# Graph convolution and graph attention layers with batch and layer normalisation

A Trainium2 kernel in raw Bass, and a series of changes to it. Each change is traced through the code, then its result is given.

Each engine runs its own instruction queue inside one block, and semaphores alone order the engines. The batch of 32 is handled as Q = 16 pairs, two pairs (s = 0, 1) per trip of loops with IT = 8 trips. TensorE writes the eight PSUM banks, ScalarE and VectorE copy or normalise them into SBUF buffers that are mostly indexed by s and reused each trip, and GpSimd prepares operands and raises variances to a power. Layer norms share lnst, lnag, lnv and lnr, and each has its own six semaphores for input, statistics, aggregate, root, reciprocal root and completion.

## The inputs

The reference program's inputs, by name, type and shape:

~~~text
x: float32 [32, 256, 128]
adj: float32 [256, 256]
L0_gnn_W1: float32 [256, 128]
L0_gnn_b1: float32 [256]
L0_gnn_g1: float32 [256]
L0_gnn_be1: float32 [256]
L0_gnn_W2: float32 [128, 256]
L0_gnn_b2: float32 [128]
L0_gnn_g2: float32 [128]
L0_gnn_be2: float32 [128]
L1_gnn_W_lin: float32 [128, 128]
L1_gnn_W_val: float32 [128, 128]
L1_gnn_a: float32 [4, 32]
L1_gnn_W_out: float32 [128, 128]
L1_gnn_src: int32 [256]
L1_gnn_dst: int32 [256]
L2_gnn_W1: float32 [128, 256]
L2_gnn_W2: float32 [256, 512]
L2_gnn_W3: float32 [512, 128]
L3_gnn_W: float32 [128, 128]
L3_gnn_a: float32 [256, 1]
~~~

## The kernel

This version passes the check below. Parts that the changes do not touch are left out, as marked.

~~~python
from contextlib import ExitStack
import concourse.bass as bass
from concourse import mybir
F32 = mybir.dt.float32
F32R = mybir.dt.float32r
I32 = mybir.dt.int32
ALU = mybir.AluOpType
ACT = mybir.ActivationFunctionType
AX_X = mybir.AxisListType.X
P = 128
B, N, D = 32, 256, 128
T = N // P
E = 256
ET = E // P
HEADS = 4
DH = D // HEADS
H0 = 256
H2A, H2B = 256, 512
GA, GB = H2A // P, H2B // P
Q = B // 2
IT = Q // 2
W = 2 * N
BN_EPS = 1e-5
LN_EPS = 1e-5
LOG_EPS = 1e-8
SLOPE = 0.2
BIG = 1e30
def build(nc, x, adj, adj_t, w1_t, w2_t, bn_cols, wv_t, wq_t, a_head, wo_t, src,
          dst, edge_cols, l2w1, l2w2, l2w3, l3w, l3a, l3w_t, out):
    ctx = ExitStack()
    with ctx:
        def sb(name, shape, dt=F32, scope=ctx):
            return scope.enter_context(nc.sbuf_tensor(name, shape, dt))
        def sem(name):
            return ctx.enter_context(nc.semaphore(name))
        def hilo(name, shape, scope=ctx):
            return sb(name + "_hi", shape, F32R, scope), sb(name + "_lo", shape, F32R, scope)
        psum = ctx.enter_context(nc.psum_tensor("psum", [P, 8, 512], F32))
        def bank(k, n=1):
            return psum[:, k:k + n, :]
        def vq_bank(s):
            return bank(2 + 2 * s, 2).rearrange("p t (j c) -> p t j c", j=2)
# ... lines 43 to 82 left out
        edges_ranked, edges_sorted, sorted_out = sem("edges_ranked"), sem("edges_sorted"), sem("sorted_out")
        sel_ready, adj_dst_done, adj_dst_out = sem("sel_ready"), sem("adj_dst_done"), sem("adj_dst_out")
        picked, a_edge_done, log_ready = sem("picked"), sem("a_edge_done"), sem("log_ready")
        weights_split, wgt_ready, wa2_ready = sem("weights_split"), sem("wgt_ready"), sem("wa2_ready")
        bst1 = sb("bst1", [P, H0 // P, Q, 6])
        bst2 = sb("bst2", [P, Q, 6])
        bagg = sb("bagg", [P, 3, 2])
        bco = sb("bco", [P, 4, 3])
        xin = sb("xin", [P, 2, T, 2, D])
        aggt = sb("aggt", [P, 2, W])
        x_in = [sem("x_in0"), sem("x_in1")]
        agg_done, agg_out = sem("agg_done"), sem("agg_out")
        h_done, h_out = sem("h_done"), sem("h_out")
        h_stat, bn1_ready = sem("h_stat"), sem("bn1_ready")
        relu_ready, o_done, o_out = sem("relu_ready"), sem("o_done"), sem("o_out")
        o_stat, bn2_ready = sem("o_stat"), sem("bn2_ready")
        bn_chain, bn_var, bn_root = sem("bn_chain"), sem("bn_var"), sem("bn_root")
        def wait_apart(dve, signal, value):
            if not isinstance(value, int):
                value = dve.snap(value)
            dve.wait_ge(dc, 1)
            dve.wait_ge(signal, value)
        def ln_sems(tag):
            return [sem(f"ln_{tag}_{k}") for k in ("y", "stats", "aggr", "root", "rstd", "done")]
        lnst = sb("lnst", [P, 2, 4, 6])
        lnag = sb("lnag", [P, 2, 4, 2])
        lnr = sb("lnr", [P, 2, 4])
        lnv = sb("lnv", [P, 2, 4])
        eps = sb("eps", [P, 1])
        log_eps = sb("log_eps", [P, 1])
        mhalf = sb("mhalf", [P, 8])
        def ln_stats(dve, y, p, sems):
            y_ok, stats, aggr = sems[:3]
            wait_apart(dve, y_ok, 2 * p + 2)
            for s in range(2):
                for k in range(4):
                    i = dve.bn_stats(lnst[:, s, k, :], y(s, k // 2, k % 2))
            i.then_inc(stats, 2)
            wait_apart(dve, stats, 2 * p + 2)
            for s in range(2):
                for k in range(4):
                    i = dve.bn_aggr(lnag[:, s, k, :], lnst[:, s, k, :])
            i.then_inc(aggr, 1)
        def ln_root(act, p, sems):
            act.wait_ge(sems[2], p + 1)
            act.activation(lnv[:].rearrange("p s k -> p (s k)"), lnag[:].rearrange("p s k c -> p (s k) c")[:, :, 1],
                           ACT.Sqrt, bias=eps[:]).then_inc(sems[3], 1)
        def var_eps(dve, p, sems):
            dve.wait_ge(sems[2], p + 1)
            dve.tensor_scalar(lnv[:].rearrange("p s k -> p (s k)"), lnag[:].rearrange("p s k c -> p (s k) c")[:, :, 1],
                              LN_EPS, None, ALU.add).then_inc(sems[3], 1)
        def ln_rstd(dve, p, sems):
            dve.wait_ge(sems[3], p + 1)
            dve.reciprocal(lnr[:], lnv[:]).then_inc(sems[4], 1)
        def ln_apply(dve, y, dst_of, p, s, sems):
            dve.wait_ge(sems[4], p + 1)
            for k in range(4):
                i = dve.tensor_scalar(dst_of(k // 2, k % 2), y(s, k // 2, k % 2), lnag[:, s, k, 0:1],
                                      lnr[:, s, k:k + 1], ALU.subtract, ALU.mult)
            i.then_inc(sems[5], 1)
        def three(pe, o, lhs, rhs, start, stop):
            pe.matmul(o, lhs[0], rhs[0], start=start, stop=False)
            pe.matmul(o, lhs[0], rhs[1], start=False, stop=False)
            return pe.matmul(o, lhs[1], rhs[0], start=False, stop=stop)
# ... lines 147 to 152 left out
        g_done, z_ready, l_ready, e_done = sem("g_done"), sem("z_ready"), sem("l_ready"), sem("e_done")
        ve_done, ve_out = sem("ve_done"), sem("ve_out")
        x_in2 = [sem("x_again0"), sem("x_again1")]
        sm = sem("softmax_chain")
        sm_exp, sm_t1, sm_t2 = sem("softmax_exp"), sem("scores_turned"), sem("attn_turned")
        wv_ready, y1_done, y1_out, o1_done = sem("wv_ready"), sem("y1_done"), sem("y1_out"), sem("o1_done")
        ln1 = ln_sems("1")
        xs_hi, xs_lo = sem("xs_hi"), sem("xs_lo")
        pt_done, pt_hi, pt_lo = sem("pt_done"), sem("pt_hi"), sem("pt_lo")
# ... lines 162 to 167 left out
        x3t_ready, x3r_ready, t3_done, xt3_out = sem("x3t_ready"), sem("x3r_ready"), sem("t3_done"), sem("xt3_out")
        s2_done, s1_out, tm_done, m_step = sem("s2_done"), sem("s1_out"), sem("tm_done"), sem("m_step")
        zt_ready, lk_ready, ex_ready = sem("zt_ready"), sem("lk_ready"), sem("ex_ready")
        exr_done, ext_out = sem("ex_turned"), sem("ext_out")
        ax_done, ax_out, o3_done, r_step = sem("ax_done"), sem("ax_out"), sem("o3_done"), sem("r_step")
        ln3 = ln_sems("3")
        stored = [sem("stored0"), sem("stored1")]
        x_nat = x.rearrange("b (t n) d -> n t b d", n=P)
# ... lines 176 to 246 left out
        SMALL = 4
        block = ctx.enter_context(nc.Block())
        @block.sync
        def _(sp):
            sp.dma_start(adj_sb[:], adj.rearrange("(t p) m -> p t m", p=P)).then_inc(s_adj, 16)
            sp.dma_start(adjt_sb[:], adj_t.rearrange("(t p) m -> p t m", p=P)).then_inc(s_adj, 16)
            def load_x(s, q, to):
                sp.dma_start(xin[:, s, 0, :, :], x_nat[:, 0, bass.ds(2 * q, 2), :]).then_inc(to[s], 16)
                sp.dma_start(xin[:, s, 1, :, :], x_nat[:, 1, bass.ds(2 * q, 2), :]).then_inc(to[s], 16)
            load_x(0, 0, x_in)
            load_x(1, 1, x_in)
            sp.dma_start(w1t[:], w1_t).then_inc(s_small, 16)
            sp.dma_start(w2t[:], w2_t.rearrange("(k p) o -> p k o", p=P)).then_inc(s_small, 16)
            sp.dma_start(bnp[:], bn_cols).then_inc(s_small, 16)
            sp.dma_start(l3a_s[:], l3a).then_inc(s_small, 16)
            for k, v in enumerate((src, dst)):
                sp.dma_start(edge_i[:, k, :], v.partition_broadcast(P)).then_inc(s_edge, 16)
            sp.dma_start(ecol_i[:].rearrange("p a t -> p (a t)"), edge_cols).then_inc(s_edge, 16)
            with sp.Fori(1, IT) as p:
                for s in range(2):
                    sp.wait_ge(agg_done, 2 * p + s - 1)
                    load_x(s, 2 * p + s, x_in)
            sp.wait_ge(agg_done, Q)
            load_x(0, 0, x_in2)
            load_x(1, 1, x_in2)
            with sp.Fori(1, IT) as p:
                for s in range(2):
                    sp.wait_ge(ln0[0], 2 * p + s - 1)
                    load_x(s, 2 * p + s, x_in2)
            with sp.Fori(0, IT) as p:
                for s in range(2):
                    sp.wait_ge(ln3[5], 2 * p + s + 1)
                    for t in range(T):
                        sp.dma_start(out_nat[:, t, bass.ds(4 * p + 2 * s, 2), :], ob[:, s, t, :, :]).then_inc(stored[s], 16)
            for s in range(2):
                sp.wait_ge(stored[s], 32 * IT)
        @block.gpsimd
        def _(pool):
            steps = [0]
            def link(ins):
                steps[0] += 1
                ins.then_inc(pc, 1)
                pool.wait_ge(pc, steps[0])
# ... lines 290 to 360 left out
            def weigh(s, q, first):
                if not first:
                    pool.wait_ge(y1_done, q - 1)
                v = vall[:, :, bass.ds(2 * q, 2), :].rearrange("p t j (h c) -> p t (j h) c", c=DH)
                w = wv[:, s].rearrange("p t j (h c) -> p t (j h) c", c=DH)
                for t in range(ET):
                    a = attn_t[:, t, bass.ds(2 * HEADS * q, 2 * HEADS)].unsqueeze(2).broadcast_to([P, 2 * HEADS, DH])
                    i = pool.tensor_tensor(w[:, t], v[:, t], a, ALU.mult)
                i.then_inc(wv_ready, 1)
            def split_x(s, q, first):
                pool.wait_ge(ln1[5], q + 1)
                if not first:
                    pool.wait_ge(pt_done, q - 1)
                pool.tensor_copy(xs[0][:, s], xn[:, q]).then_inc(xs_hi, 1)
                pool.wait_ge(pz, 1)
                pool.wait_ge(xs_hi, q + 1)
                pool.tensor_tensor(xs[1][:, s], xn[:, q], xs[0][:, s], ALU.subtract).then_inc(xs_lo, 1)
            def power(p, sems):
                pool.wait_ge(sems[3], p + 1)
                pool.tensor_tensor(lnr[:].rearrange("p s k -> p (s k)"), lnv[:].rearrange("p s k -> p (s k)"), mhalf[:],
                                   ALU.pow).then_inc(sems[4], 1)
            pool.wait_ge(ve_out, Q)
            pool.wait_ge(sm, 10)
            weigh(0, 0, True)
# ... lines 385 to 398 left out
            def take_turned(s, q, first):
                pool.wait_ge(ln2[5], q + 1)
                if not first:
                    pool.wait_ge(t3_done, q - 1)
                pool.tensor_copy(x3t[:, s], xn[:, q]).then_inc(x3t_ready, 1)
            def take_values(s, q, first):
                if not first:
                    pool.wait_ge(ax_done, q - 1)
                pool.tensor_copy(x3r[:, s], xn[:, q]).then_inc(x3r_ready, 1)
            for s in range(2):
# ... lines 409 to 431 left out
        def _(dve):
            steps = [0]
            def link(ins):
                steps[0] += 1
                ins.then_inc(dc, 1)
                dve.wait_ge(dc, steps[0])
# ... lines 438 to 481 left out
            def bn_link(ins):
                cs[0] += 1
                ins.then_inc(bn_chain, 1)
                dve.wait_ge(bn_chain, cs[0])
            def coefficients(ks, stats, bias, gamma, beta, turn):
                mean, rstd, scale, shift = (bco[:, c, ks] for c in range(4))
                for n, k in enumerate(range(ks.start, ks.stop)):
                    i = dve.bn_aggr(bagg[:, k, :], stats[n])
                i.then_inc(bn_var, 1)
                dve.wait_ge(bn_var, turn)
                bn_link(dve.tensor_tensor(mean, bagg[:, ks, 0], bias, ALU.add))
                dve.wait_ge(bn_root, turn)
                bn_link(dve.reciprocal(rstd, rstd))
                dve.tensor_tensor(shift, bias, mean, ALU.subtract)
# ... lines 496 to 511 left out
            def y0_of(s, t, j):
                return y0[:, s, t, j, :]
            def sum0(p):
                for s in range(2):
                    q = 2 * p + s
                    dve.wait_ge(t1_done, q + 1)
                    dve.wait_ge(x_in2[s], 32 * (p + 1))
                    dve.tensor_tensor(y0[:, s], bank(s)[:, 0, :].rearrange("p (t j d) -> p t j d", t=T, j=2),
                                      xin[:, s], ALU.add).then_inc(ln0[0], 1)
                ln_stats(dve, y0_of, p, ln0)
            def norm0(p, first):
                ln_rstd(dve, p, ln0)
                for s in range(2):
                    if not first:
                        dve.wait_ge(x1_kept, 2 * p + s - 1)
                        dve.wait_ge(t2_done, 2 * p + s - 1)
                    ln_apply(dve, y0_of, lambda t, j: x1r[:, s, t, j, :], p, s, ln0)
            def x1_low(p):
                for s in range(2):
                    q = 2 * p + s
                    dve.wait_ge(xt_hi, q + 1)
                    dve.tensor_tensor(xt[1][:, s, :], bank(s)[:, 0, :], xt[0][:, s, :], ALU.subtract).then_inc(xt_lo, 1)
            def vq_low(p):
                for s in range(2):
                    q = 2 * p + s
                    dve.wait_ge(vq_hi_ok, q + 1)
                    dve.tensor_tensor(vq[1][:, s], vq_bank(s), vq[0][:, s], ALU.subtract).then_inc(vq_lo_ok, 1)
            def leaky(p):
                for s in range(2):
                    q = 2 * p + s
                    dve.wait_ge(z_ready, q + 1)
                    dve.scalar_tensor_tensor(out=l1[:, s, :], in0=z1[:, s, :], scalar=SLOPE, in1=z1[:, s, :],
                                             op0=ALU.mult, op1=ALU.max).then_inc(l_ready, 1)
# ... lines 545 to 547 left out
            x1_low(0)
            with dve.Fori(0, IT - 1) as p:
                sum0(p + 1)
                vq_low(p)
# ... lines 552 to 557 left out
            def sm_link(ins):
                ss[0] += 1
                ins.then_inc(sm, 1)
                dve.wait_ge(sm, ss[0])
# ... lines 562 to 578 left out
            def add_ln(s, q, done, psum_bank, sems):
                dve.wait_ge(done, q + 1)
                xq = xn[:, q]
                dve.tensor_tensor(xq, bank(psum_bank)[:, 0, :].rearrange("p (t j d) -> p t j d", t=T, j=2), xq,
                                  ALU.add).then_inc(sems[0], 1)
            def row(p):
                return lambda s, t, j: xn[:, 2 * p + s, t, j, :]
            def apply(p, sems):
                for s in range(2):
                    ln_apply(dve, row(p), lambda t, j: row(p)(s, t, j), p, s, sems)
            def norm(p, sems):
                ln_stats(dve, row(p), p, sems)
                ln_rstd(dve, p, sems)
                apply(p, sems)
            def layer1(p, first):
                for s in range(2):
                    add_ln(s, 2 * p + s, o1_done, 2 + s, ln1)
                if not first:
                    apply(p - 1, ln1)
                    wait_apart(dve, ln1[5], 2 * p)
                ln_stats(dve, row(p), p, ln1)
                var_eps(dve, p, ln1)
            layer1(0, True)
            with dve.Fori(1, IT) as p:
                layer1(p, False)
            apply(IT - 1, ln1)
            def layer2(p, first):
                for s in range(2):
                    dve.wait_ge(pt_hi, 2 * p + s + 1)
                    dve.tensor_tensor(pt[1][:, s, :], bank(4 + s)[:, 0, :], pt[0][:, s, :], ALU.subtract).then_inc(pt_lo, 1)
                for s in range(2):
                    dve.wait_ge(h1_hi, 2 * p + s + 1)
                    dve.scalar_tensor_tensor(out=h1[1][:, s].rearrange("p j t f -> p (j t f)"),
                                             in0=bank(2 * s, 2).rearrange("p k c -> p (k c)"), scalar=0.0,
                                             in1=h1[0][:, s].rearrange("p j t f -> p (j t f)"),
                                             op0=ALU.max, op1=ALU.subtract).then_inc(h1_lo, 1)
                for s in range(2):
                    dve.wait_ge(qt_hi, 2 * p + s + 1)
                    dve.tensor_tensor(qt[1][:, s], bank(2 * s, 2), qt[0][:, s], ALU.subtract).then_inc(qt_lo, 1)
                if not first:
                    norm(p - 1, ln2)
                for s in range(2):
                    dve.wait_ge(s3_hi, 2 * p + s + 1)
                    dve.tensor_tensor(s3[1][:, s], bank(s)[:, 0, :].rearrange("p (t j d) -> p t j d", t=T, j=2),
                                      s3[0][:, s], ALU.subtract).then_inc(s3_lo, 1)
                for s in range(2):
                    add_ln(s, 2 * p + s, o2_done, 2 + s, ln2)
            layer2(0, True)
            with dve.Fori(1, IT) as p:
                layer2(p, False)
            norm(IT - 1, ln2)
            def scores3(p):
                for s in range(2):
                    q = 2 * p + s
                    dve.wait_ge(s2_done, q + 1)
                    dve.tensor_copy(s1c[:, s, :], bank(6 + s)[:, 0, 0:4]).then_inc(s1_out, 1)
                    for k in range(4):
                        i = dve.tensor_tensor_reduce(out=tm[:, s, k, :], in0=bank(s)[:, 0, (k % 2) * N:(k % 2 + 1) * N],
                                                     in1=mask[:, k // 2, :], scale=1.0, scalar=-2 * BIG, op0=ALU.add,
                                                     op1=ALU.max, accum_out=m3[:, s, k:k + 1])
                    i.then_inc(tm_done, 1)
                dve.wait_ge(tm_done, 2 * p + 2)
                dve.wait_ge(s1_out, 2 * p + 2)
                dve.tensor_tensor(zm[:, 0], m3[:], s1c[:], ALU.add).then_inc(m_step, 1)
                dve.wait_ge(m_step, 3 * p + 1)
                dve.scalar_tensor_tensor(out=zm[:, 1], in0=zm[:, 0], scalar=SLOPE, in1=zm[:, 0],
                                         op0=ALU.mult, op1=ALU.max).then_inc(m_step, 1)
                dve.wait_ge(m_step, 3 * p + 2)
                dve.tensor_scalar(zm[:, 2], zm[:, 1], -1.0, None, ALU.mult).then_inc(m_step, 1)
            def leaky3(p):
                for s in range(2):
                    dve.wait_ge(zt_ready, 2 * p + s + 1)
                    dve.scalar_tensor_tensor(out=lk[:, s].rearrange("p k n -> p (k n)"),
                                             in0=zt[:, s].rearrange("p k n -> p (k n)"), scalar=SLOPE,
                                             in1=zt[:, s].rearrange("p k n -> p (k n)"),
                                             op0=ALU.mult, op1=ALU.max).then_inc(lk_ready, 1)
            def weights3(p, first):
                if not first:
                    dve.wait_ge(ln3[0], 2 * p)
                dve.wait_ge(ex_ready, 2 * p + 2)
                dve.reciprocal(ri[:], rs[:]).then_inc(r_step, 1)
            def sum3(p, first):
                if not first:
                    dve.wait_ge(ln3[5], 2 * p)
                dve.wait_ge(r_step, p + 1)
                for s in range(2):
                    q = 2 * p + s
                    dve.wait_ge(o3_done, q + 1)
                    for t in range(T):
                        for j in range(2):
                            k = 2 * t + j
                            i = dve.scalar_tensor_tensor(
                                out=y3[:, s, t, j, :], in0=bank(3 + 2 * s)[:, 0, k * D:(k + 1) * D], scalar=ri[:, s, k:k + 1],
                                in1=xn[:, q, t, j, :], op0=ALU.mult, op1=ALU.add)
                    i.then_inc(ln3[0], 1)
            def y3_of(s, t, j):
                return y3[:, s, t, j, :]
            def norm3(p, first):
                for s in range(2):
                    if not first:
                        dve.wait_ge(stored[s], 32 * p)
                    ln_apply(dve, y3_of, lambda t, j: ob[:, s, t, j, :], p, s, ln3)
            dve.wait_ge(o2_done, Q)
            scores3(0)
            leaky3(0)
            weights3(0, True)
            scores3(1)
            leaky3(1)
            sum3(0, True)
            def step3(p, first, last):
                weights3(p, False)
                if not last:
                    scores3(p + 1)
                ln_stats(dve, y3_of, p - 1, ln3)
                var_eps(dve, p - 1, ln3)
                if not last:
                    leaky3(p + 1)
                norm3(p - 1, first)
                sum3(p, False)
            step3(1, True, False)
            with dve.Fori(2, IT - 1) as p:
                step3(p, False, False)
            step3(IT - 1, False, True)
            ln_stats(dve, y3_of, IT - 1, ln3)
            var_eps(dve, IT - 1, ln3)
            norm3(IT - 1, False)
        @block.scalar
        def _(act):
            act.wait_ge(deg_done, 1)
            act.activation(root_bc[:], bank(0)[:, 0, 0:N], ACT.Sqrt)
            act.activation(root[:], bank(1)[:, 0, 0:T], ACT.Sqrt).then_inc(deg_root, 1)
            def pass1(p):
                for s in range(2):
                    q = 2 * p + s
                    act.wait_ge(h_done, q + 1)
                    act.activation(hraw[:, :, q, :], bank(2 + 2 * s, 2), ACT.Copy).then_inc(h_out, 1)
            with act.Fori(0, IT) as p:
                pass1(p)
            act.wait_ge(edges_sorted, 1)
            act.activation(sorted_bc[:], bank(6)[:, 0, :].rearrange("p (a e) -> p a e", a=2), ACT.Copy)
            act.activation(wa[:], bank(7)[:, 0, 4:6], ACT.Copy)
            act.activation(sorted_col[:], bank(7)[:, 0, 0:ET], ACT.Copy).then_inc(sorted_out, 1)
            def bn_sqrt(ks, turn):
                act.wait_ge(bn_var, turn)
                act.activation(bco[:, 1, ks], bagg[:, ks, 1], ACT.Sqrt, bias=eps[:]).then_inc(bn_root, 1)
            bn_sqrt(slice(0, 2), 1)
            act.wait_ge(bn1_ready, 1)
            with act.Fori(0, Q) as q:
                for k in range(H0 // P):
                    i = act.activation(hraw[:, k, q, :], hraw[:, k, q, :], ACT.Relu, bias=bco[:, 3, k:k + 1], scale=bco[:, 2, k:k + 1])
                i.then_inc(relu_ready, 1)
            act.wait_ge(adj_dst_done, 1)
            act.activation(adj_dst[:], bank(6)[:, 0, :].rearrange("p (t e) -> p t e", t=T), ACT.Copy).then_inc(adj_dst_out, 1)
            bn_sqrt(slice(2, 3), 2)
            act.wait_ge(bn2_ready, 1)
            def bn_out(p, first):
                for s in range(2):
                    q = 2 * p + s
                    if not first:
                        act.wait_ge(t1_done, q - 1)
                    act.activation(bnt[:, s, :], oraw[:, q, :], ACT.Identity, bias=bco[:, 3, 2:3], scale=bco[:, 2, 2:3]).then_inc(bnt_ready, 1)
            def x1_high(p):
                for s in range(2):
                    q = 2 * p + s
                    act.wait_ge(t2_done, q + 1)
                    act.activation(xt[0][:, s, :], bank(s)[:, 0, :], ACT.Copy).then_inc(xt_hi, 1)
            def vq_high(p):
                for s in range(2):
                    q = 2 * p + s
                    act.wait_ge(vq_done, q + 1)
                    act.activation(vq[0][:, s], vq_bank(s), ACT.Copy).then_inc(vq_hi_ok, 1)
            def gathered(p):
                for s in range(2):
                    q = 2 * p + s
                    act.wait_ge(g_done, q + 1)
                    act.activation(z1[:, s, :], bank(2 + 2 * s)[:, 0, :], ACT.Copy).then_inc(z_ready, 1)
                for s in range(2):
                    q = 2 * p + s
                    act.wait_ge(ve_done, q + 1)
                    act.activation(vall[:, :, bass.ds(2 * q, 2), :],
                                   bank(3 + 2 * s)[:, 0, :].rearrange("p (t j d) -> p t j d", t=ET, j=2), ACT.Copy).then_inc(ve_out, 1)
            bn_out(0, True)
            ln_root(act, 0, ln0)
            bn_out(1, False)
            x1_high(0)
            with act.Fori(0, IT - 2) as p:
                vq_high(p)
                ln_root(act, p + 1, ln0)
                gathered(p)
                bn_out(p + 2, False)
                x1_high(p + 1)
            vq_high(IT - 2)
            ln_root(act, IT - 1, ln0)
            gathered(IT - 2)
            x1_high(IT - 1)
            vq_high(IT - 1)
            gathered(IT - 1)
            act.wait_ge(a_edge_done, 1)
            act.activation(log_a[:], bank(6)[:, 0, 0:E], ACT.Ln, bias=log_eps[:]).then_inc(log_ready, 1)
            act.wait_ge(sm, 5)
            act.activation(sc[:, 5, :], sc[:, 0, :], ACT.Exp).then_inc(sm_exp, 1)
            with act.Fori(0, IT) as p:
                for s in range(2):
                    q = 2 * p + s
                    act.wait_ge(y1_done, q + 1)
                    act.activation(y1t[:, s, :], bank(s)[:, 0, :], ACT.Copy).then_inc(y1_out, 1)
            def layer2(p, first):
                for s in range(2):
                    act.wait_ge(pt_done, 2 * p + s + 1)
                    act.activation(pt[0][:, s, :], bank(4 + s)[:, 0, :], ACT.Copy).then_inc(pt_hi, 1)
                for s in range(2):
                    act.wait_ge(h1_done, 2 * p + s + 1)
                    act.activation(h1[0][:, s].rearrange("p j t f -> p (j t f)"), bank(2 * s, 2).rearrange("p k c -> p (k c)"),
                                   ACT.Relu).then_inc(h1_hi, 1)
                for s in range(2):
                    act.wait_ge(qt_done, 2 * p + s + 1)
                    act.activation(qt[0][:, s], bank(2 * s, 2), ACT.Copy).then_inc(qt_hi, 1)
                for s in range(2):
                    for g in range(GB):
                        act.wait_ge(h2_done, GB * (2 * p + s) + g + 1)
                        act.activation(h2[:, s, g, :], bank(4 + g)[:, 0, :], ACT.Relu).then_inc(h2_out, 1)
                        if s == 0 and g == 2 and not first:
                            ln_root(act, p - 1, ln2)
                for s in range(2):
                    act.wait_ge(s3_done, 2 * p + s + 1)
                    act.activation(s3[0][:, s], bank(s)[:, 0, :].rearrange("p (t j d) -> p t j d", t=T, j=2),
                                   ACT.Copy).then_inc(s3_hi, 1)
            layer2(0, True)
            with act.Fori(1, IT) as p:
                layer2(p, False)
            ln_root(act, IT - 1, ln2)
            def turned3(p):
                for s in range(2):
                    act.wait_ge(t3_done, 2 * p + s + 1)
                    act.activation(xt3[:, s, :], bank(s)[:, 0, :], ACT.Copy).then_inc(xt3_out, 1)
            def sum_scores(p, s):
                act.wait_ge(tm_done, 2 * p + s + 1)
                act.wait_ge(s1_out, 2 * p + s + 1)
                for k in range(4):
                    i = act.activation(zt[:, s, k, :], tm[:, s, k, :], ACT.Identity, bias=s1c[:, s, k:k + 1])
                i.then_inc(zt_ready, 1)
            def exps(p, s, first):
                act.wait_ge(m_step, 3 * p + 3)
                act.wait_ge(lk_ready, 2 * p + s + 1)
                if not first:
                    act.wait_ge(r_step, p)
                    act.wait_ge(exr_done, 2 * p + s - 1)
                for k in range(4):
                    i = act.activation(ex[:, s, k, :], lk[:, s, k, :], ACT.Exp, bias=zm[:, 2, s, k:k + 1],
                                       accum_out=rs[:, s, k:k + 1])
                i.then_inc(ex_ready, 1)
            def turned_exps(p, s):
                act.wait_ge(exr_done, 2 * p + s + 1)
                act.activation(ext[:, s].rearrange("p j t n -> p (j t n)"),
                               bank(2 + 2 * s, 2).rearrange("p k c -> p (k c)"), ACT.Copy).then_inc(ext_out, 1)
            def attended(p, s):
                act.wait_ge(ax_done, 2 * p + s + 1)
                act.activation(axt[:, s, :], bank(2 + 2 * s)[:, 0, :], ACT.Copy).then_inc(ax_out, 1)
            def step3(p, turn, soft):
                if soft:
                    sum_scores(p + 1, 0)
                turned_exps(p, 0)
                turned_exps(p, 1)
                if soft:
                    sum_scores(p + 1, 1)
                if turn:
                    turned3(p + 2)
                if soft:
                    exps(p + 1, 0, False)
                attended(p, 0)
                if soft:
                    exps(p + 1, 1, False)
                attended(p, 1)
            act.wait_ge(o2_done, Q)
            turned3(0)
            for s in range(2):
                sum_scores(0, s)
            turned3(1)
            for s in range(2):
                exps(0, s, True)
            with act.Fori(0, IT - 2) as p:
                step3(p, True, True)
            step3(IT - 2, False, True)
            step3(IT - 1, False, False)
        @block.tensor
        def _(pe):
            pe.wait_ge(deg_ready, 1)
            for t in range(T):
                pe.matmul(bank(0)[:, 0, 0:N], ones[:], degm[:, t, :], start=(t == 0), stop=(t == T - 1))
            for m in range(T):
                for t in range(T):
                    i = pe.matmul(bank(1)[:, 0, m:m + 1], degm[:, t, m * P:(m + 1) * P], ones[:, 0:1],
                                  start=(t == 0), stop=(t == T - 1))
            i.then_inc(deg_done, 1)
            pe.wait_ge(a_hat_ready, 1)
            def pass1(p, first):
                for s in range(2):
                    pe.wait_ge(x_in[s], 32 * (p + 1))
                    for j in range(2):
                        for t in range(T):
                            i = pe.matmul(bank(s)[:, 0, j * N:(j + 1) * N], xin[:, s, t, j, :], a_hat_t[:, t, :],
                                          start=(t == 0), stop=(t == T - 1))
                    i.then_inc(agg_done, 1)
                for s in range(2):
                    q = 2 * p + s
                    pe.wait_ge(agg_out, q + 1)
                    if not first:
                        pe.wait_ge(h_out, q - 1)
                    for k in range(H0 // P):
                        i = pe.matmul(bank(2 + 2 * s + k)[:, 0, :], w1t[:, k * P:(k + 1) * P], aggt[:, s, :], start=True, stop=True)
                    i.then_inc(h_done, 1)
            pass1(0, True)
            with pe.Fori(1, IT) as p:
                pass1(p, False)
            pe.wait_ge(edges_ranked, 1)
# ... lines 894 to 904 left out
            def pass2(p, first):
                for s in range(2):
                    q = 2 * p + s
                    pe.wait_ge(relu_ready, q + 1)
                    if not first:
                        pe.wait_ge(o_out, q - 1)
                    for k in range(H0 // P):
                        i = pe.matmul(bank(s)[:, 0, :], w2t[:, k, :], hraw[:, k, q, :], start=(k == 0), stop=(k == 1))
                    i.then_inc(o_done, 1)
            pass2(0, True)
            with pe.Fori(1, IT) as p:
                pass2(p, False)
            pe.wait_ge(sel_ready, 1)
# ... lines 918 to 924 left out
            def turn_out(p, first):
                for s in range(2):
                    q = 2 * p + s
                    pe.wait_ge(bnt_ready, q + 1)
                    if not first:
                        pe.wait_ge(xt_lo, q - 1)
                    for t in range(T):
# ... lines 932 to 935 left out
            def turn_x1(p):
                for s in range(2):
                    q = 2 * p + s
                    pe.wait_ge(ln0[5], q + 1)
                    for j in range(2):
                        for t in range(T):
                            k = 2 * j + t
                            i = pe.transpose(bank(s)[:, 0, k * P:(k + 1) * P], x1r[:, s, t, j, :], ident[:])
                    i.then_inc(t2_done, 1)
            def project(p, first):
                for s in range(2):
                    q = 2 * p + s
                    pe.wait_ge(xt_lo, q + 1)
                    if not first:
                        pe.wait_ge(z_ready, q - 1)
                        pe.wait_ge(ve_out, q - 1)
                    for t in range(T):
                        for j in range(2):
# ... lines 954 to 971 left out
            def score(p):
                for s in range(2):
                    q = 2 * p + s
                    pe.wait_ge(l_ready, q + 1)
                    for e in range(ET):
                        for j in range(2):
                            i = pe.matmul(bank(7)[:, 0, bass.ds(e * P + HEADS * (2 * q + j), HEADS)],
                                          l1[:, s, j * E + e * P:j * E + (e + 1) * P], head_a[:], start=True, stop=True)
                    i.then_inc(e_done, 1)
            turn_out(0, True)
            turn_x1(0)
            turn_out(1, False)
            project(0, True)
            gather(0)
            turn_x1(1)
            score(0)
            with pe.Fori(1, IT - 1) as p:
                turn_out(p + 1, False)
                project(p, False)
                gather(p)
                turn_x1(p + 1)
                score(p)
            project(IT - 1, False)
            gather(IT - 1)
            score(IT - 1)
            pe.wait_ge(picked, 1)
            for t in range(T):
                i = pe.matmul(bank(6)[:, 0, 0:E], ones[:], prod[:, t, :], start=(t == 0), stop=(t == T - 1))
            i.then_inc(a_edge_done, 1)
            pe.wait_ge(ve_out, Q)
            pe.wait_ge(sm, 1)
            for t in range(ET):
                i = pe.transpose(bank(5)[:, 0, t * P:(t + 1) * P], esb[:, t, :], ident[:])
            i.then_inc(sm_t1, 1)
            pe.wait_ge(sm, 9)
            for t in range(ET):
                i = pe.transpose(bank(6)[:, 0, t * P:(t + 1) * P], sc[:, 0, t * P:(t + 1) * P], ident[:])
            i.then_inc(sm_t2, 1)
            def layer1b(p, first):
                for s in range(2):
                    q = 2 * p + s
                    pe.wait_ge(wv_ready, q + 1)
                    for j in range(2):
                        for e in range(ET):
                            i = pe.matmul(bank(s)[:, 0, j * N:(j + 1) * N], wv[:, s, e, j, :], sel_src_t[:, e, :],
                                          start=(e == 0), stop=(e == ET - 1))
                    i.then_inc(y1_done, 1)
                for s in range(2):
                    q = 2 * p + s
                    pe.wait_ge(y1_out, q + 1)
                    if not first:
                        pe.wait_ge(ln1[0], q - 1)
                    for t in range(T):
                        for j in range(2):
# ... lines 1026 to 1029 left out
            layer1b(0, True)
            with pe.Fori(1, IT) as p:
                layer1b(p, False)
            pe.wait_ge(wgt_ready, 1)
            def layer2(p, first):
                for s in range(2):
                    q = 2 * p + s
                    pe.wait_ge(xs_lo, q + 1)
                    if not first:
                        pe.wait_ge(h2_out, GB * (2 * p - 1) + s + 1)
                    for j in range(2):
# ... lines 1041 to 1044 left out
                for s in range(2):
                    q = 2 * p + s
                    pe.wait_ge(pt_lo, q + 1)
                    if not first:
                        if s == 0:
                            pe.wait_ge(s3_lo, 2 * p)
# ... lines 1051 to 1102 left out
            def turn3(p, first):
                for s in range(2):
                    q = 2 * p + s
                    pe.wait_ge(x3t_ready, q + 1)
                    if not first:
                        pe.wait_ge(tm_done, q - 1)
                    for j in range(2):
                        for t in range(T):
# ... lines 1111 to 1113 left out
            def scores3(p):
                for s in range(2):
                    q = 2 * p + s
                    pe.wait_ge(xt3_out, q + 1)
                    for t in range(T):
                        for j in range(2):
                            k = 2 * t + j
                            pe.matmul(bank(6 + s)[:, 0, k:k + 1], xt3[:, s, j * N + t * P:j * N + (t + 1) * P], wa[:, 0:1],
                                      start=True, stop=True)
                    pe.matmul(bank(s)[:, 0, :], wa2_bc[:], xt3[:, s, :], start=True, stop=True).then_inc(s2_done, 1)
            def turn_exps(p, first):
                for s in range(2):
                    q = 2 * p + s
                    pe.wait_ge(ex_ready, q + 1)
                    if not first:
                        pe.wait_ge(ax_out, q - 1)
                        pe.wait_ge(ln3[0], q - 1)
                    for j in range(2):
                        for c in range(T):
                            for t in range(T):
                                i = pe.transpose(bank(2 + 2 * s + j)[:, 0, c * N + t * P:c * N + (t + 1) * P],
                                                 ex[:, s, 2 * t + j, c * P:(c + 1) * P], ident[:])
                    i.then_inc(exr_done, 1)
            def attend(p):
                for s in range(2):
                    q = 2 * p + s
                    pe.wait_ge(ext_out, q + 1)
                    pe.wait_ge(x3r_ready, q + 1)
                    for j in range(2):
                        for c in range(T):
                            i = pe.matmul(bank(2 + 2 * s)[:, 0, j * N:(j + 1) * N], x3r[:, s, c, j, :], ext[:, s, j, c, :],
                                          start=(c == 0), stop=(c == T - 1))
                    i.then_inc(ax_done, 1)
            def output3(p):
                for s in range(2):
                    q = 2 * p + s
                    pe.wait_ge(ax_out, q + 1)
                    for t in range(T):
                        for j in range(2):
                            k = 2 * t + j
                            i = pe.matmul(bank(3 + 2 * s)[:, 0, k * D:(k + 1) * D], axt[:, s, j * N + t * P:j * N + (t + 1) * P],
                                          l3w_s[:], start=True, stop=True)
                    i.then_inc(o3_done, 1)
            def step3(p, first, last):
                turn_exps(p, first)
                if not last:
                    turn3(p + 2, False)
                attend(p)
                if not last:
                    scores3(p + 2)
                output3(p)
# ... lines 1165 to 1175 left out
def kernel(**inputs):
# ... lines 1177 to 1194 left out
    aps = {k: nc.dram_tensor("in_" + k, v.shape, mybir.dt.from_np(v.dtype), kind="ExternalInput").ap() for k, v in arrays.items()}
    out = nc.dram_tensor("out_x", (B, N, D), F32, kind="ExternalOutput").ap()
# ... lines 1197 to 1200 left out
~~~

## The check

Each version is built for the chip and then run in the instruction-level simulator with its race detector on. The run must end, and the outputs must be finite and agree with the reference within bounds. A version can fail by a data race (a PSUM bank conflict among them), a semaphore race, a deadlock, NaN or inf, wrong values, a read of memory that it has not written, or a refusal by the build. The simulator fills memory that was never written with NaN and refuses most reads of bytes that still belong to an earlier tile.

## Change 1, to the kernel above

~~~diff
--- before.py
+++ after.py
@@ -98,8 +98,6 @@
         o_stat, bn2_ready = sem("o_stat"), sem("bn2_ready")
         bn_chain, bn_var, bn_root = sem("bn_chain"), sem("bn_var"), sem("bn_root")
         def wait_apart(dve, signal, value):
-            if not isinstance(value, int):
-                value = dve.snap(value)
             dve.wait_ge(dc, 1)
             dve.wait_ge(signal, value)
         def ln_sems(tag):
@@ -595,7 +593,6 @@
                     add_ln(s, 2 * p + s, o1_done, 2 + s, ln1)
                 if not first:
                     apply(p - 1, ln1)
-                    wait_apart(dve, ln1[5], 2 * p)
                 ln_stats(dve, row(p), p, ln1)
                 var_eps(dve, p, ln1)
             layer1(0, True)
~~~

The change removes layer1's wait on ln1[5] between apply(p - 1, ln1) and ln_stats, and has wait_apart pass its value on without dve.snap. Two things are to be checked: whether apply(p - 1, ln1) finishes reading lnag and lnr before bn_aggr and the Pool's power overwrite them, and whether an unsnapped value in wait_apart gives the intended threshold in every Fori iteration.

apply(p - 1, ln1) is eight `dve.tensor_scalar` instructions that read lnag and lnr as scalars. Behind it, ln_stats ends its eight bn_stats with `i.then_inc(stats, 2)` and then runs `wait_apart(dve, stats, 2 * p + 2)`. For p = 1 this needs 4: 2 from p = 0 and 2 from this trip's last bn_stats. The Trainium skill's PSUM page calls VectorE's queue a strict FIFO, so that completion covers the eight reads before bn_aggr writes lnag. power(p) needs ln1[3] at p + 1, which var_eps raises only after `dve.wait_ge(sems[2], p + 1)`, hence after bn_aggr. lnr is written later still.

ln_stats hands wait_apart `2 * p + 2`, an int when p is an int and an arithmetic expression over the loop variable inside Fori. var_eps passes `p + 1` of the same p straight to `dve.wait_ge` in the same body. Neither is a hand-written register that could go stale. Over Fori(1, IT) the thresholds are 4, 6, up to 16, while ln1[0] and stats each rise by 2 per trip, so every wait asks for its own trip's count.

Verdict: it passes the check.

Result: the version passed the check.

## Change 2, on top of change 1

~~~diff
--- before.py
+++ after.py
@@ -654,9 +654,7 @@
                     dve.wait_ge(ln3[0], 2 * p)
                 dve.wait_ge(ex_ready, 2 * p + 2)
                 dve.reciprocal(ri[:], rs[:]).then_inc(r_step, 1)
-            def sum3(p, first):
-                if not first:
-                    dve.wait_ge(ln3[5], 2 * p)
+            def sum3(p):
                 dve.wait_ge(r_step, p + 1)
                 for s in range(2):
                     q = 2 * p + s
@@ -681,7 +679,7 @@
             weights3(0, True)
             scores3(1)
             leaky3(1)
-            sum3(0, True)
+            sum3(0)
             def step3(p, first, last):
                 weights3(p, False)
                 if not last:
@@ -691,7 +689,7 @@
                 if not last:
                     leaky3(p + 1)
                 norm3(p - 1, first)
-                sum3(p, False)
+                sum3(p)
             step3(1, True, False)
             with dve.Fori(2, IT - 1) as p:
                 step3(p, False, False)
~~~

The change removes from sum3 the wait on ln3[5] and the parameter first, and adjusts the calls. Two things are to be checked: whether norm3(p - 1) has finished reading y3 before sum3(p) writes it, and whether norm3(p - 1) has finished reading lnag and lnr before ln_stats(p) and the Pool's power(p) for ln3 overwrite them.

y3 is indexed by s, t and j without p, so norm3(0) reads the slots that sum3(1) writes. In step3(1) VectorE's order is leaky3(2), norm3(0), sum3(1). sum3(1) keeps `dve.wait_ge(r_step, p + 1)`, met by weights3(1) at the head of the step, and `dve.wait_ge(o3_done, q + 1)`, which asks for 3. output3(1) raises that after ax_out 3 from attended(1, 0). On ScalarE attended(1, 0) follows exps(2, 0), which waited for lk_ready 5, the first instruction of leaky3(2). That instruction stands two before norm3(0)'s first read of y3.

Nothing in those waits shows the read complete, so the write of y3 races with it. On a chip seven other VectorE instructions lie between the two, and the Trainium skill's VectorE page found one enough even for a read after a write, so there the data should survive; the simulator's rule is broken all the same.

ln_stats(p) opens by waiting for ln3[0] at 2p + 2, raised by sum3(p)'s last instruction, behind norm3(p - 1) in the FIFO. power(p) follows var_eps(p). lnag and lnr are safe; y3 is not.

Verdict: it fails with a data race.

Result: the version failed with a data race.

~~~text
RaceCondition: Single-core race (core 0)
WRITE(y3) without proper synchronization with prior op READ(y3) which is DVE instruction #977, but this WRITE is only synchronized with DVE instructions through #975.
Prior Instruction I-1358 : DVE TensorScalarPtr wait:S[ln_3_rstd]>=1 out=[dt.float32@ob_set:[[1024, 128], [1, 128]]] in=[dt.float32@y3_set:[[1024, 128], [1, 128]], dt.float32@lnag_set:[[16, 128], [1, 1]], dt.float32@lnr_set:[[8, 128], [1, 1]]] op0=AluOpType.subtract reverse0=False op1=AluOpType.mult reverse1=False apply_transpose=False is_tensor_scalar_addr=False is_scalar_tensor_tensor=False is_tensor_tensor_scan=False negate_second_output=False 
[cut]
~~~

## Change 3, to the kernel above

~~~diff
--- before.py
+++ after.py
@@ -782,6 +782,7 @@
                     q = 2 * p + s
                     act.wait_ge(y1_done, q + 1)
                     act.activation(y1t[:, s, :], bank(s)[:, 0, :], ACT.Copy).then_inc(y1_out, 1)
+                ln_root(act, p, ln1)
             def layer2(p, first):
                 for s in range(2):
                     act.wait_ge(pt_done, 2 * p + s + 1)
@@ -811,55 +812,46 @@
                 for s in range(2):
                     act.wait_ge(t3_done, 2 * p + s + 1)
                     act.activation(xt3[:, s, :], bank(s)[:, 0, :], ACT.Copy).then_inc(xt3_out, 1)
-            def sum_scores(p, s):
-                act.wait_ge(tm_done, 2 * p + s + 1)
-                act.wait_ge(s1_out, 2 * p + s + 1)
-                for k in range(4):
-                    i = act.activation(zt[:, s, k, :], tm[:, s, k, :], ACT.Identity, bias=s1c[:, s, k:k + 1])
-                i.then_inc(zt_ready, 1)
-            def exps(p, s, first):
+            def sum_scores(p):
+                for s in range(2):
+                    act.wait_ge(tm_done, 2 * p + s + 1)
+                    act.wait_ge(s1_out, 2 * p + s + 1)
+                    for k in range(4):
+                        i = act.activation(zt[:, s, k, :], tm[:, s, k, :], ACT.Identity, bias=s1c[:, s, k:k + 1])
+                    i.then_inc(zt_ready, 1)
+            def exps(p, first):
                 act.wait_ge(m_step, 3 * p + 3)
-                act.wait_ge(lk_ready, 2 * p + s + 1)
                 if not first:
                     act.wait_ge(r_step, p)
-                    act.wait_ge(exr_done, 2 * p + s - 1)
-                for k in range(4):
-                    i = act.activation(ex[:, s, k, :], lk[:, s, k, :], ACT.Exp, bias=zm[:, 2, s, k:k + 1],
-                                       accum_out=rs[:, s, k:k + 1])
-                i.then_inc(ex_ready, 1)
-            def turned_exps(p, s):
-                act.wait_ge(exr_done, 2 * p + s + 1)
-                act.activation(ext[:, s].rearrange("p j t n -> p (j t n)"),
-                               bank(2 + 2 * s, 2).rearrange("p k c -> p (k c)"), ACT.Copy).then_inc(ext_out, 1)
-            def attended(p, s):
-                act.wait_ge(ax_done, 2 * p + s + 1)
-                act.activation(axt[:, s, :], bank(2 + 2 * s)[:, 0, :], ACT.Copy).then_inc(ax_out, 1)
-            def step3(p, turn, soft):
-                if soft:
-                    sum_scores(p + 1, 0)
-                turned_exps(p, 0)
-                turned_exps(p, 1)
-                if soft:
-                    sum_scores(p + 1, 1)
-                if turn:
-                    turned3(p + 2)
-                if soft:
-                    exps(p + 1, 0, False)
-                attended(p, 0)
-                if soft:
-                    exps(p + 1, 1, False)
-                attended(p, 1)
+                for s in range(2):
+                    act.wait_ge(lk_ready, 2 * p + s + 1)
+                    if not first:
+                        act.wait_ge(exr_done, 2 * p + s - 1)
+                    for k in range(4):
+                        i = act.activation(ex[:, s, k, :], lk[:, s, k, :], ACT.Exp, bias=zm[:, 2, s, k:k + 1],
+                                           accum_out=rs[:, s, k:k + 1])
+                    i.then_inc(ex_ready, 1)
+            def turned_exps(p):
+                for s in range(2):
+                    act.wait_ge(exr_done, 2 * p + s + 1)
+                    act.activation(ext[:, s].rearrange("p j t n -> p (j t n)"),
+                                   bank(2 + 2 * s, 2).rearrange("p k c -> p (k c)"), ACT.Copy).then_inc(ext_out, 1)
+            def attended(p):
+                for s in range(2):
+                    act.wait_ge(ax_done, 2 * p + s + 1)
+                    act.activation(axt[:, s, :], bank(2 + 2 * s)[:, 0, :], ACT.Copy).then_inc(ax_out, 1)
             act.wait_ge(o2_done, Q)
             turned3(0)
-            for s in range(2):
-                sum_scores(0, s)
-            turned3(1)
-            for s in range(2):
-                exps(0, s, True)
-            with act.Fori(0, IT - 2) as p:
-                step3(p, True, True)
-            step3(IT - 2, False, True)
-            step3(IT - 1, False, False)
+            sum_scores(0)
+            exps(0, True)
+            with act.Fori(0, IT - 1) as p:
+                turned_exps(p)
+                turned3(p + 1)
+                attended(p)
+                sum_scores(p + 1)
+                exps(p + 1, False)
+            turned_exps(IT - 1)
+            attended(IT - 1)
         @block.tensor
         def _(pe):
             pe.wait_ge(deg_ready, 1)
~~~

The change adds ln_root(act, p, ln1) to the scalar engine's y1t loop and reorders its third-layer work, with turned3(p + 1) after turned_exps(p). Two things are to be checked: whether lnv and the count of ln1[3] stay right with both ln_root and var_eps serving ln1, and whether the tensor engine's order can satisfy exr_done before it needs xt3_out for p + 1.

var_eps(0, ln1) on VectorE and the new ln_root(0, ln1) on ScalarE both wait for ln1[2] at 1, both write the whole of lnv, and both add 1 to ln1[3]. The last bn_aggr raises ln1[2]; var_eps is the VectorE instruction after it. ScalarE's wait therefore shows VectorE finished through that bn_aggr and no further, so its write of lnv is unordered against var_eps's write. One stores variance plus epsilon, the other its square root, so a chip is harmed too. ln1[3] also climbs by 2 per trip, so power(1), which needs 2, can be released by trip 0 alone.

TensorE's step3(0) issues scores3(2), which waits for xt3_out 5, ahead of step3(1)'s turn_exps(1). ScalarE now runs turned_exps(1), which waits for exr_done 3, ahead of turned3(2), which would raise xt3_out to 5. Only turn_exps(1) raises exr_done to 3, so the circle closes: this is a second fault, a deadlock. It lies behind `act.wait_ge(o2_done, Q)`, in the third layer, and the race on lnv occurs in the first.

Verdict: it fails with a data race.

Result: the version failed with a data race.

~~~text
RaceCondition: Single-core race (core 0)
WRITE(lnv) without proper synchronization with prior op WRITE(lnv) which is DVE instruction #403, but this WRITE is only synchronized with DVE instructions through #402.
Prior Instruction I-900 : DVE TensorScalarPtr wait:S[ln_1_aggr]>=1 out=[dt.float32@lnv_set:[[8, 128], [1, 8]]] in=[dt.float32@lnag_set+1:[[16, 128], [2, 8]], 0.00001] op0=AluOpType.add reverse0=False op1=AluOpType.bypass reverse1=False apply_transpose=False is_tensor_scalar_addr=False is_scalar_tensor_tensor=False is_tensor_tensor_scan=False negate_second_output=False  update:S[ln_1_root]++1
[cut]
~~~

## Change 4, on top of change 1

~~~diff
--- before.py
+++ after.py
@@ -593,6 +593,7 @@
                     add_ln(s, 2 * p + s, o1_done, 2 + s, ln1)
                 if not first:
                     apply(p - 1, ln1)
+                    wait_apart(dve, ln1[5], 2 * p)
                 ln_stats(dve, row(p), p, ln1)
                 var_eps(dve, p, ln1)
             layer1(0, True)
@@ -654,9 +655,7 @@
                     dve.wait_ge(ln3[0], 2 * p)
                 dve.wait_ge(ex_ready, 2 * p + 2)
                 dve.reciprocal(ri[:], rs[:]).then_inc(r_step, 1)
-            def sum3(p, first):
-                if not first:
-                    dve.wait_ge(ln3[5], 2 * p)
+            def sum3(p):
                 dve.wait_ge(r_step, p + 1)
                 for s in range(2):
                     q = 2 * p + s
@@ -681,7 +680,7 @@
             weights3(0, True)
             scores3(1)
             leaky3(1)
-            sum3(0, True)
+            sum3(0)
             def step3(p, first, last):
                 weights3(p, False)
                 if not last:
@@ -691,7 +690,7 @@
                 if not last:
                     leaky3(p + 1)
                 norm3(p - 1, first)
-                sum3(p, False)
+                sum3(p)
             step3(1, True, False)
             with dve.Fori(2, IT - 1) as p:
                 step3(p, False, False)
~~~

The change puts layer1's wait_apart on ln1[5] back and removes sum3's wait on ln3[5] together with its parameter first. Two things are to be checked: whether lnag and lnr are overwritten for ln3 only after norm3(p - 1) has finished reading them, and whether sum3(p) writes y3 only after norm3(p - 1) has finished reading it.

ln_stats(p) for ln3 opens with `wait_apart(dve, y_ok, 2 * p + 2)`, where y_ok is ln3[0]. sum3 raises ln3[0] once per s, so for p = 1 the 4 comes from sum3(1)'s last instruction, which stands behind norm3(0) on VectorE's strict FIFO queue. bn_aggr therefore writes lnag after norm3(0) has read it. power(1) waits for ln3[3] at 2, raised by var_eps(1) after bn_aggr, so lnr is ordered as well.

norm3(0) reads `y3[:, s, t, j, :]` and sum3(1), next in the queue, writes the same addresses, since no index holds p. sum3(1) now waits for r_step 2 and o3_done 3. weights3(1) raised r_step before norm3(0) was issued. o3_done 3 needs ax_out 3, from attended(1, 0); ScalarE issues that behind exps(2, 0), released by lk_ready 5 from leaky3(2)'s first instruction. Both proofs end ahead of norm3(0), so its first read of y3 is still open when sum3(1) may write there. The race detector refuses this, although seven VectorE instructions between that read and that write should keep the data intact on a chip.

Verdict: it fails with a data race.

Result: the version failed with a data race.

~~~text
RaceCondition: Single-core race (core 0)
WRITE(y3) without proper synchronization with prior op READ(y3) which is DVE instruction #977, but this WRITE is only synchronized with DVE instructions through #975.
Prior Instruction I-1360 : DVE TensorScalarPtr wait:S[ln_3_rstd]>=1 out=[dt.float32@ob_set:[[1024, 128], [1, 128]]] in=[dt.float32@y3_set:[[1024, 128], [1, 128]], dt.float32@lnag_set:[[16, 128], [1, 1]], dt.float32@lnr_set:[[8, 128], [1, 1]]] op0=AluOpType.subtract reverse0=False op1=AluOpType.mult reverse1=False apply_transpose=False is_tensor_scalar_addr=False is_scalar_tensor_tensor=False is_tensor_tensor_scan=False negate_second_output=False 
[cut]
~~~

## Change 5, to the kernel above

~~~diff
--- before.py
+++ after.py
@@ -595,7 +595,6 @@
                     add_ln(s, 2 * p + s, o1_done, 2 + s, ln1)
                 if not first:
                     apply(p - 1, ln1)
-                    wait_apart(dve, ln1[5], 2 * p)
                 ln_stats(dve, row(p), p, ln1)
                 var_eps(dve, p, ln1)
             layer1(0, True)
~~~

The change removes layer1's wait_apart on ln1[5] between apply(p - 1, ln1) and ln_stats, and keeps wait_apart itself as it was. Two things are to be checked: whether apply(p - 1, ln1) has finished reading lnr before the Pool's power(p) writes it, and whether it has finished reading lnag before bn_aggr for p writes it.

lnr is read by the eight `dve.tensor_scalar` instructions of apply(p - 1, ln1). power(p) writes it after `pool.wait_ge(sems[3], p + 1)`. ln1[3] rises by 1 per trip, in var_eps(p), which waits for ln1[2] at p + 1 and stands behind ln_stats(p) and so behind apply(p - 1) on VectorE's strict FIFO queue. The increment fires on var_eps's completion, so GpSimd sees p + 1 only once the eight reads are over. lnv is safe too: apply(p - 1) itself waits for ln1[4] at p, raised when power(p - 1) has finished reading lnv, and var_eps(p) comes later.

lnag is read by the same eight instructions and written by bn_aggr for p. Between them are eight bn_stats, the last carrying `i.then_inc(stats, 2)`, and then `wait_apart(dve, stats, 2 * p + 2)`. At p = 1 the threshold is 4, of which p = 0 supplied 2, so it needs this trip's last bn_stats. That instruction was queued behind apply(0), so its completion puts the reads of lnag before the writes. At p = 7 the threshold is 16 against 14 earlier counts.

Verdict: it passes the check.

Result: the version passed the check.
